# A change to a kernel

A Trainium2 kernel in raw Bass. Each change is traced through the code before it is run; then its result is given, and at the end why.

## The inputs

From the reference program:

~~~python
kernel_name = 'mk_flamingo_gated_d1_seqx_r4_57fc34'
~~~

The reference program's inputs, by name, type and shape:

~~~text
x: float32 [4, 512, 256]
ctx_2048: float32 [4, 512, 512]
mask_BxS2_ik0: int32 [4, 512]
g_xattn: float32 [1]
g_ffn: float32 [1]
L0_xattn_b: float32 [1]
L0_ffn_w_gate: int32 [768, 256]
L0_ffn_w_up: int32 [768, 256]
L0_ffn_w_down: int32 [256, 768]
~~~

## The kernel

This version passes the check below. Parts that the changes do not touch are left out, as marked.

~~~python
from contextlib import ExitStack
import concourse.bass as bass
from concourse import mybir
F32 = mybir.dt.float32
F16 = mybir.dt.float16
BF16 = mybir.dt.bfloat16
I32 = mybir.dt.int32
ALU = mybir.AluOpType
ACT = mybir.ActivationFunctionType
AX = mybir.AxisListType
P = 128
NH, DH = 8, 32
HG = P // DH
NG = NH // HG
NPART = 3
LN_EPS = 1e-5
MASK_STEP = -1e30
W_SCALE = 1.0 / 127.0
W_LIMIT = 2047.0
H_SHRINK = 1.0 / 8.0
SQUARES = 512
WARM_UP = 8
K_LIMIT = 60000.0
WIDE = "wide_"
class Plan:
    def __init__(self, common, branch, early_banks, banks, emptied_by):
        self.emptied_by = emptied_by
        self.nth, self.of_kind, self.fill, self.who, self.rank = {}, {}, {}, [], []
        self.banks, self.before, last = [], [], {}
        for place, step in enumerate(common + branch):
            kind = step[0].removeprefix(WIDE)
            assert step not in self.nth, step
            self.nth[step] = len(self.of_kind.setdefault(kind, []))
            self.of_kind[kind].append(step)
            engine = emptied_by_engine(kind, step)
            if engine is not None:
                n = self.fill[step] = len(self.who)
                choice = early_banks if place < len(common) else banks
                bank = choice[n % len(choice)]
                self.banks.append(bank)
                self.before.append(last.get(bank))
                last[bank] = n
                self.who.append(engine)
                self.rank.append(self.who.count(engine))
    def bank(self, step):
        return self.banks[self.fill[step]]
    def filled(self, step):
        return self.fill[step] + 1
    def emptied(self, step):
        n = self.fill[step]
        return self.emptied_by[self.who[n]], self.rank[n]
    def last_user(self, step):
        n = self.before[self.fill[step]]
        return None if n is None else (self.emptied_by[self.who[n]], self.rank[n])
    def early_users(self, bank):
        mine = [n for n, b in enumerate(self.banks) if b == bank]
        return [(self.emptied_by[who], max(self.rank[n] for n in mine if self.who[n] == who))
                for who in self.emptied_by if any(self.who[n] == who for n in mine)]
def emptied_by_engine(kind, step):
    if kind in ("mask_t", "k_stack", "flag_sum", "row_max", "attn_t", "k_block"):
        return "dve"
    if kind in ("mask_rows", "max_t", "q_wide", "n_t"):
        return "act"
    if kind == "q_stack":
        return "dve" if step[1] == 1 and step[2] % 2 else "act"
    if kind == "w_t":
        return "dve"
    if kind == "w_wide":
        return "act" if step[1] % 2 else "dve"
    return None
def narrow_steps(B, MT, NC):
    c, R = NC - 1, 2 * B
    queries = lambda h: [("q_stack", h // 2, 2 * (h % 2) + i) for i in range(2)]
    maxima = lambda h: [("row_max", h // 2, c, 2 * (h % 2) + i, g) for i in range(2) for g in range(NG)]
    sq = lambda i: ("squares", i)
    steps = [("stats", 1, 0), ("mask_t",), ("warm_up",), ("norm1", 0), ("high", 1, 0), ("low", 1, 0), ("k_parts", 0),
             ("mask_parts",), ("mask_rows",), ("dup", 0), ("stats", 1, 1), ("q_stack", 0, 0), ("k_stack", 0),
             ("norm1", 1), ("q_stack", 0, 1), ("high", 1, 1), ("low", 1, 1), *maxima(0)[:2], ("dup", 1),
             *maxima(0)[2:], sq(0), *queries(1), ("max_split", 0), ("max_t", 0), ("k_parts", 1), ("stats", 1, 2)]
    chores = [[sq(1)], [("w_cast", 0)], [sq(2), sq(3)], [("k_stack", 1)], [("w_t", 0)],
              [("w_cast", 1), ("w_t", 1), sq(4)],
              [sq(5), sq(6)], [("w_t", 2)], [sq(7), sq(8), ("w_t", 3)], [sq(9)], [("check",)],
              [("flag_sum",)],
              [("w_cast", 2)], [("w_t", 4)], [("w_t", 5)], [("k_parts", 2)], [("k_stack", 2)]]
    units = [(h, m) for h in range(R) for m in range(MT)]
    PER = MT
    LAG = 3
    steps, here = [], steps
    def put(ok, *what):
        steps.extend(what if ok else ())
    def unit(n):
        put(0 <= n < len(units), ("hidden", *units[n % len(units)]))
        put(0 <= n - 1 < len(units), ("h_split", *units[(n - 1) % len(units)]))
        put(0 <= n - LAG < len(units), ("down", *units[(n - LAG) % len(units)]))
        put(0 <= n - LAG < len(units) and (n - LAG) % MT == MT - 1, ("finish", (n - LAG) // MT))
    def product(n):
        put(0 <= n < len(units), ("product", *units[n % len(units)]))
    steps += here
    for r in range(R):
        n = (r - 3) * PER + PER // 2
        ahead, queued, done, normed = r + 1 < R, r + 2 < R, r >= 1, r >= 2
        mx = maxima(r + 1) if ahead else [None] * 4
        q = queries(r + 2) if queued else [None] * 2
        b, half = divmod(r, 2)
        pb, ph = divmod(r - 1, 2)
        def scores(i):
            put(True, ("scores", b, half, i // 2, c, i % 2))
        def chore():
            put(bool(chores), *(chores.pop(0) if chores else ()))
        scores(0)
        put(normed, ("norm2", r - 2))
        unit(n)
        chore()
        put(ahead, mx[0])
        product(n)
        put(done, ("weigh_o", pb, ph, 1, c), ("weigh_d", pb, ph, 0, c), ("weigh_d", pb, ph, 1, c),
            ("o_copy", pb, ph, 1))
        put(queued, ("norm1", r + 2), ("high", 1, r + 2))
        put(ahead, mx[1])
        unit(n + 1)
        chore()
        put(normed, ("high", 2, r - 2), ("low", 2, r - 2))
        scores(1)
        put(ahead, mx[2])
        product(n + 1)
        put(queued, ("low", 1, r + 2))
        unit(n + 2)
        chore()
        put(ahead, mx[3])
        put(normed, ("n_t", r - 2))
        put(done, ("attn_t", pb, 2 * ph))
        put(ahead, ("max_split", r + 1))
        scores(2)
# ... lines 134 to 147 left out
        chore()
        put(done, ("stats", 2, r - 1))
        unit(n + 5)
        put(queued, q[1])
        product(n + 5)
        put(r % 2 == 1 and r > 1 and b + 2 < B, ("k_parts", b + 2))
        put(r % 2 == 0 and r > 2 and b + 1 < B, ("k_stack", b + 1))
        put(r + 3 < R, ("stats", 1, r + 3))
        if r == 1:
            split = len(steps)
# ... lines 158 to 166 left out
    product(n + 2)
    put(True, ("stats", 2, h), ("n_t", h - 1))
    unit(n + 3)
    put(True, ("norm2", h))
# ... lines 171 to 181 left out
def wide_steps(B, MT, NC):
# ... lines 183 to 185 left out
    for b in range(B):
        steps += [("load", b)] + [(part, *w, 2 * b + h) for h in range(2) for part, w in (("stats", (1,)), ("norm1", ()))]
        steps += [("q_wide", b, g) for g in range(NG)] + [("mask_rows", b)]
        steps += [("k_block", b, c, g) for c in range(NC) for g in range(NG)]
# ... lines 190 to 199 left out
    for r in range(R):
        steps += [("stats", 2, r), ("norm2", r), ("n_t", r)]
        steps += [(kind, r, m) for m in range(MT) for kind in ("hidden", "product")]
        steps += [("down", r, m) for m in range(MT)] + [("finish", r)]
    return drain, [(WIDE + s[0], *s[1:]) for s in steps]
def flamingo_block_kernel(nc, x, ctx, mask, g_xattn, g_ffn, attn_b, w_gate, w_up, w_down, out):
    B, S, D = x.shape
    SK = ctx.shape[1]
    HID = w_gate.shape[0]
    QT, NC, MT, KD = S // P, SK // P, HID // P, D // P
    LAST = NC - 1
    NT, R, SH = B * QT, 2 * B, S // 2
    assert (NH * DH, ctx.shape[2], D, QT, NC) == (D, 2 * D, 256, 4, 4)
    Q_SCALE_SQ = 1.0 / DH
    stack = ExitStack()
    with stack:
        def sb(name, shape, dt):
            return stack.enter_context(nc.sbuf_tensor(name, shape, dt))
        def sem(name):
            return stack.enter_context(nc.semaphore(name))
        x_sb = sb("x_sb", [P, NT, D], F32)
        kv = sb("kv", [P, B, 2 * D], F32)
        kv_rest = sb("kv_rest", [P, LAST, 2 * D], F32)
        NLB = 4
# ... lines 224 to 229 left out
        NPB = 8
# ... lines 231 to 237 left out
        NHB = 4
# ... lines 239 to 254 left out
        y_scale = sb("y_scale", [P, 1], F32)
        stats = sb("stats", [P, 2, 6], F32)
        mv = sb("mv", [P, NLB, 2, 2], F32)
        var_eps = sb("var_eps", [P, NLB, 2], F32)
# ... lines 259 to 267 left out
        NSUMS = 3 * MT * D // SQUARES + 1
        square_sums = sb("square_sums", [P, NSUMS], F32)
        dump = sb("dump", [P, B, D], F32)
        NZERO = B * NC + NSUMS
        checks = sb("checks", [P, NZERO + B], F32)
        verdict = sb("verdict", [1, 4], F32)
        wide_flag = sb("wide_flag", [1, 1], I32)
# ... lines 275 to 291 left out
        ps = stack.enter_context(nc.psum_tensor("ps", [P, 8, 512], F32))
        WORK, SCORES, O_BANK, HID_BANKS, Y_BANK = (0, 1), (2, 3), 4, (5, 6), 7
        def bank32(n):
            return ps[:, n, :]
        def bank16(n):
            return ps[:, n, :].bitcast(F16)
        def bankb(n):
            return ps[:, n, :].bitcast(BF16)
        def sums_at(wide):
            return bank32(HID_BANKS[0])[:, 0:SH] if wide else bank32(O_BANK)[:, SH:2 * SH]
# ... lines 302 to 307 left out
        CONSTS = 12 + NPART
# ... lines 309 to 311 left out
        dve_done = sem("dve_done")
# ... lines 313 to 316 left out
        k_high, k_low = sem("k_high"), sem("k_low")
        var_ready, rstd_ready = sem("var_ready"), sem("rstd_ready")
        normed1, normed2 = sem("normed1"), sem("normed2")
        norm_high, norm_low, q_doubled = sem("norm_high"), sem("norm_low"), sem("q_doubled")
        w_cast, w_wide_cast = sem("w_cast"), sem("w_wide_cast")
        work_filled = sem("work_filled")
        emptied_by = {"dve": sem("work_emptied_dve"), "act": sem("work_emptied_act")}
        max_split = sem("max_split")
        scores_filled, exp_done = sem("scores_filled"), sem("exp_done")
        o_summed, weighed, o_copied = sem("o_summed"), sem("weighed"), sem("o_copied")
        x1_ready = sem("x1_ready")
        hid_filled, tanh_done, h_made = sem("hid_filled"), sem("tanh_done"), sem("h_made")
        h_high, h_low, down_done = sem("h_high"), sem("h_low"), sem("down_done")
        y_read = sem("y_read")
        stored = sem("stored")
        common, narrow = narrow_steps(B, MT, NC)
        drain, wide = wide_steps(B, MT, NC)
        plans = {is_wide: Plan(common, rest, WORK + HID_BANKS, WORK, emptied_by)
                 for is_wide, rest in ((False, narrow), (True, drain + wide))}
        branch = {False: narrow, True: drain + wide}
        def ln_slot(plan, kind, which, r):
            pre = WIDE if kind.startswith(WIDE) else ""
            return plan.nth[pre + "stats", which, r] % NLB
        def norm_before(plan, kind, which, r):
            pre = WIDE if kind.startswith(WIDE) else ""
            place = plan.nth[pre + "stats", which, r]
            return None if place < NLB else plan.of_kind["stats"][place - NLB]
        def wait_normed(eng, plan, stats_step):
            kind, which, r = stats_step
            step = (kind.replace("stats", f"norm{which}"), r)
            if step in plan.nth:
                eng.wait_ge(normed1 if which == 1 else normed2, plan.nth[step] + 1)
        def wait_norm_used(eng, plan, kind, which, r):
            before = norm_before(plan, kind, which, r)
            if before is None:
                return
            k, w, p = before
            if not k.startswith(WIDE):
                if ("low", w, p) in plan.nth:
                    eng.wait_ge(norm_low, plan.nth["low", w, p] + 1)
            elif w == 1:
                if (WIDE + "q_wide", p // 2, NG - 1) in plan.nth:
                    eng.wait_ge(work_filled, plan.filled((WIDE + "q_wide", p // 2, NG - 1)))
            else:
                eng.wait_ge(work_filled, plan.filled((WIDE + "n_t", p)))
        def norm_parts(plan, step):
            kind, which, r = step
            slot = ln_slot(plan, kind, which, r)
            if which == 2:
                n = r % 2
                return norm32[:, slot, :, :], norm16[:, n, 0, :, :], norm16[:, n, 1, :, :]
            full = norm32[:, slot, :, :].rearrange("p t (h d) -> p (t h) d", h=NH)
            return full, q_parts[:, r % NLB, :, 0, 0, :], q_parts[:, r % NLB, :, 0, 1, :]
        def key_parts(b):
            full = kv[:, b, 0:D].rearrange("p (h d) -> p h d", h=NH).unsqueeze(2).to_broadcast((P, NH, 2, DH))
            return full, k_parts[:, b % 2, :, 0, :, :], k_parts[:, b % 2, :, 1, :, :]
        def mask_blocks(step, table):
            blocks = table.rearrange("p (b c) k -> p b c k", c=NC)
            return blocks[:, :, LAST, :] if len(step) == 1 else blocks[:, step[1], :, :]
        def chunk_kv(b, c):
            return kv[:, b, :] if c == LAST else kv_rest[:, c, :]
        def q_stack_out(plan, step):
            _, b, qt = step
            return (q_stacks[:, b, :, qt * P:(qt + 1) * P],
                    bank16(plan.bank(step)).rearrange("p (h k) -> p h k", h=NH))
        def weights_out(plan, step):
            w, half = divmod(step[1], 2)
            got = bank16(plan.bank(step))[:, 0:MT * P].rearrange("p (m k) -> p m k", m=MT)
            if w < 2:
                return w_gu_t[:, w, half, :].rearrange("p (m k) -> p m k", m=MT), got
            return w_d_t[:, :, half * P:(half + 1) * P], got
        def wide_weights_out(plan, step):
            wh, part = divmod(step[1], 2)
            w, half = divmod(wh, 2)
            M2 = MT // 2
            got = bank32(plan.bank(step))[:, 0:M2 * P].rearrange("p (m k) -> p m k", m=M2)
            if w < 2:
                return (w_gu_t32[:, w, half, part * M2 * P:(part + 1) * M2 * P]
                        .rearrange("p (m k) -> p m k", m=M2), got)
            return w_d_t32[:, part * M2:(part + 1) * M2, half * P:(half + 1) * P], got
        block = stack.enter_context(nc.Block())
        def load_x(eng, r):
            eng.dma_start(x_sb[:, 2 * r:2 * r + 2, :],
                          x[r // 2, (r % 2) * SH:(r % 2 + 1) * SH, :].rearrange("(t p) d -> p t d", p=P)
                          ).then_inc(x_loaded[r], 16)
        def load_kv(eng, b):
            eng.dma_start(kv[:, b, :], ctx[b, LAST * P:SK, :]).then_inc(kv_loaded[b], 16)
        @block.sync
        def _(sp):
            load_x(sp, 0)
            for n, g in enumerate((g_xattn, g_ffn, attn_b)):
                sp.dma_start(gates[:, n:n + 1], g.partition_broadcast(P)).then_inc(gates_loaded, 16)
            load_x(sp, 1)
            load_kv(sp, 1)
            load_x(sp, 2)
            for i, w in ((0, w_gate), (1, w_up)):
                sp.dma_start(w_raw[:, i, :].rearrange("p (m d) -> p m d", d=D),
                             w.rearrange("(m p) d -> p m d", p=P)).then_inc(w_loaded[i], 16)
            load_x(sp, 3)
            sp.dma_start(w_raw[:, 2, :].rearrange("p (t h) -> p t h", h=HID),
                         w_down.rearrange("(t p) h -> p t h", p=P)).then_inc(w_loaded[2], 16)
            for b in range(2, B):
                load_kv(sp, b)
            for r in range(4, R):
                load_x(sp, r)
            def stores(is_wide):
                plan = plans[is_wide]
                for step in branch[is_wide]:
                    kind = step[0].removeprefix(WIDE)
                    if kind == "load":
                        b = step[1]
                        if b == 0:
                            sp.wait_ge(x1_ready, sum(s[0] == "attn_t" for s in common))
                            load_x(sp, 0)
                        if b >= 1:
                            used = plan.nth[WIDE + "weigh_d", b - 1, 1, NG - 1, NC - 1]
                            sp.wait_ge(weighed, used + 1)
                        sp.dma_start(kv_rest[:, :, :], ctx[b, 0:LAST * P, :].rearrange("(c p) d -> p c d", p=P)
                                     ).then_inc(kv_rest_loaded, 16)
                    elif kind == "finish":
                        r = step[1]
                        sp.wait_ge(y_read, r + 1)
                        sp.dma_start(out[r // 2, (r % 2) * SH:(r % 2 + 1) * SH, :].rearrange("(t p) d -> p t d", p=P),
                                     x_sb[:, 2 * r:2 * r + 2, :]).then_inc(stored, 16)
            sp.wait_ge(flag_ready, 1)
            flag = sp.value_load(wide_flag[0:1, 0:1], min_val=0, max_val=2)
            with sp.If(flag > 0):
                stores(True)
            with sp.Else():
                stores(False)
            sp.wait_ge(stored, 16 * R)
        @block.gpsimd
        def _(pool):
            for m in (ident32[:, :], ident16[:, :], identb[:, :], sum_cols[:, :, :]):
                pool.memset(m, 0.0).then_inc(pool_done, 1)
            pool.memset(neg_half[:, :], -0.5).then_inc(pool_done, 1)
            pool.memset(ones32[:, :], 1.0).then_inc(pool_done, 1)
            pool.memset(ones_b[:, :], 1.0).then_inc(pool_done, 1)
            pool.memset(head_rows[:, :], 0.0).then_inc(pool_done, 1)
            pool.wait_ge(pool_done, 8)
            for m in (ident32, ident16, identb):
                pool.affine_select(out=m[:, :], in_=m[:, :], compare_op=ALU.not_equal, fill=1.0, base=0,
                                   pattern=[[-1, P]], channel_multiplier=1).then_inc(pool_done, 1)
            pool.affine_select(out=sum_cols[:, :, :], in_=sum_cols[:, :, :], compare_op=ALU.not_equal, fill=1.0,
                               base=0, pattern=[[-1, NG], [1, DH]], channel_multiplier=0).then_inc(pool_done, 1)
            for part in range(NPART):
                if part:
                    pool.wait_ge(pool_done, 12 + part)
                pool.affine_select(out=head_rows[:, :], in_=head_rows[:, :], compare_op=ALU.not_equal, fill=1.0,
                                   base=-NH * part, pattern=[[-1, NH]], channel_multiplier=1).then_inc(pool_done, 1)
            def run(plan, steps):
                for step in steps:
                    kind = step[0].removeprefix(WIDE)
                    if kind == "stats":
                        place = plan.nth[step]
                        pool.wait_ge(var_ready, place + 1)
                        pool.tensor_tensor(rstd[:, place % NLB, :], var_eps[:, place % NLB, :], neg_half[:, :],
                                           ALU.pow).then_inc(rstd_ready, 1)
                    elif kind == "norm2":
                        r = step[1]
                        slot = ln_slot(plan, step[0], 2, r)
                        pre = step[0].replace("norm2", "stats")
                        pool.wait_ge(rstd_ready, plan.nth[pre, 2, r] + 1)
                        wait_norm_used(pool, plan, step[0], 2, r)
                        for i in range(2):
                            ins = pool.tensor_scalar(norm32[:, slot, i, :], x_sb[:, 2 * r + i, :],
                                                     neg_mean[:, slot, i:i + 1], rstd[:, slot, i:i + 1],
                                                     ALU.add, ALU.mult)
                        ins.then_inc(normed2, 1)
                    elif kind == "low":
                        pool.wait_ge(norm_high, plan.nth["high", step[1], step[2]] + 1)
                        full, high, low = norm_parts(plan, step)
                        pool.tensor_tensor(low, full, high, ALU.subtract).then_inc(norm_low, 1)
                    elif kind == "k_parts":
                        b = step[1]
                        pool.wait_ge(k_high, b + 1)
                        full, high, low = key_parts(b)
                        pool.tensor_tensor(low, full, high, ALU.subtract).then_inc(k_low, 1)
                    elif kind == "attn_t":
                        n = plan.nth[step]
                        t = step[1] * QT + step[2]
                        pool.wait_ge(*plan.emptied(step))
                        pool.tensor_tensor(x_sb[:, t, :], x_sb[:, t, :], attn[:, n % 2, :],
                                           ALU.add).then_inc(x1_ready, 1)
                    elif kind == "h_split":
                        _, r, m = step
                        n = r * MT + m
                        pool.wait_ge(h_high, n + 1)
                        pool.tensor_tensor(h16[:, r % 2, m, 1, :], h32[:, n % NHB, :], h16[:, r % 2, m, 0, :],
                                           ALU.subtract).then_inc(h_low, 1)
            run(plans[False], common)
            pool.wait_ge(flag_ready, 1)
            flag = pool.value_load(wide_flag[0:1, 0:1], min_val=0, max_val=2)
            with pool.If(flag > 0):
                run(plans[True], branch[True])
            with pool.Else():
                run(plans[False], narrow)
        @block.scalar
        def _(act):
            act.dma_start(mask_raw[:, :], mask.rearrange("b (c k) -> (b c) k", k=P)).then_inc(mask_loaded, 16)
            load_kv(act, 0)
            act.wait_ge(pool_done, CONSTS)
            act.activation(max_sel[:, :, :], head_rows[:, :].unsqueeze(2).to_broadcast((P, NH, P)), ACT.Copy
                           ).then_inc(selector_ready, 1)
            def run(plan, steps):
                for step in steps:
                    kind, is_wide = step[0].removeprefix(WIDE), step[0].startswith(WIDE)
                    if kind == "high":
                        _, which, r = step
                        wait_normed(act, plan, ("stats", which, r))
                        old = r - (NLB if which == 1 else 2)
                        if old >= 0:
                            act.wait_ge(work_filled, plan.filled(
                                ("q_stack", old // 2, 2 * (old % 2) + 1) if which == 1 else ("n_t", old)))
                        full, high, _ = norm_parts(plan, step)
                        act.activation(high, full, ACT.Copy).then_inc(norm_high, 1)
                        if step == ("high", 1, 1):
                            act.wait_ge(gates_loaded, 48)
                            act.activation(tanh_g[:, :], gates[:, 0:2], ACT.Tanh).then_inc(tanh_ready, 1)
                    elif kind == "mask_rows":
                        act.wait_ge(zeros_written, 1)
                        act.wait_ge(work_filled, plan.filled(step))
                        act.activation(mask_blocks(step, bias_rows)[0:NPART, :, :],
                                       bankb(plan.bank(step))[0:NPART, 0:4 * P].rearrange("p (c k) -> p c k", k=P),
# ... lines 541 to 548 left out
                    elif kind == "squares":
# ... lines 550 to 552 left out
                        if i < NSUMS - 1:
                            w, part = divmod(i, MT * D // SQUARES)
                            act.wait_ge(w_loaded[w], 16)
                            act.activation(dump[:, 0:SQUARES // D, :],
                                           w_raw[:, w, part * SQUARES:(part + 1) * SQUARES].rearrange(
                                               "p (m d) -> p m d", d=D), ACT.Square,
                                           accum_out=square_sums[:, i:i + 1]).then_inc(squares_summed, 1)
                        else:
                            for b in range(B):
                                act.wait_ge(kv_loaded[b], 16)
                            act.activation(dump[:, :, :], kv[:, :, 0:D], ACT.Square, scale=W_LIMIT / K_LIMIT,
                                           accum_out=square_sums[:, i:i + 1]).then_inc(squares_summed, 1)
                    elif kind == "q_wide":
                        act.wait_ge(work_filled, plan.filled(step))
# ... lines 567 to 626 left out
                    elif kind == "h_split":
                        _, r, m = step
                        n = r * MT + m
                        act.wait_ge(h_made, n + 1)
                        if r >= 2:
                            act.wait_ge(down_done, (r - 2) * MT + m + 1)
                        act.activation(h16[:, r % 2, m, 0, :], h32[:, n % NHB, :], ACT.Copy).then_inc(h_high, 1)
            run(plans[False], common)
            act.wait_ge(flag_ready, 1)
            flag = act.value_load(wide_flag[0:1, 0:1], min_val=0, max_val=2)
            with act.If(flag > 0):
                run(plans[True], branch[True])
            with act.Else():
                run(plans[False], narrow)
        @block.vector
        def _(dve):
            count = [0]
            def mine(ins):
                ins.then_inc(dve_done, 1)
                count[0] += 1
            def wait_mine():
                dve.wait_ge(dve_done, count[0])
            def mask_steps(step, plan):
                dve.wait_ge(mask_loaded, 16)
                dve.tensor_copy(mask_f[:, :], mask_raw[:, :]).then_inc(mask_cast, 1)
                dve.wait_ge(work_filled, plan.filled(step))
                dve.tensor_copy(mask_k[:, :], bank32(plan.bank(step))[:, 0:B * NC]).then_inc(emptied_by["dve"], 1)
                dve.wait_ge(*plan.emptied(step))
                mine(dve.tensor_scalar(key_bias[:, :], mask_k[:, :], -1.0, 1.0, ALU.mult, ALU.add))
                mine(dve.tensor_scalar(checks[:, 0:B * NC], mask_k[:, :], 0.0, None, ALU.not_equal))
                last = mask_k[:, :].rearrange("p (b c) -> p b c", c=NC)[:, :, LAST]
                mine(dve.tensor_scalar(checks[:, NZERO:NZERO + B], last, 1.0, None, ALU.is_ge))
                wait_mine()
                mine(dve.memset(checks[:, 0:B * NC].rearrange("p (b c) -> p b c", c=NC)[:, :, LAST], 0.0))
            def mask_parts_steps():
                wait_mine()
                dve.wait_ge(gates_loaded, 48)
                mine(dve.tensor_scalar(key_bias[:, :], key_bias[:, :], MASK_STEP, gates[:, 2:3], ALU.mult, ALU.add))
                wait_mine()
                dve.tensor_scalar(key_bias[:, :], key_bias[:, :], 3e38, -3e38, ALU.min, ALU.max
                                  ).then_inc(key_bias_ready, 1)
                dve.wait_ge(key_bias_ready, 1)
                mine(dve.tensor_copy(bias_parts[:, :, 0], key_bias[:, :]))
                wait_mine()
                mine(dve.tensor_tensor(rest[:, :], key_bias[:, :], bias_parts[:, :, 0], ALU.subtract))
                wait_mine()
                mine(dve.tensor_copy(bias_parts[:, :, 1], rest[:, :]))
                wait_mine()
                dve.tensor_tensor(bias_parts[:, :, 2], rest[:, :], bias_parts[:, :, 1], ALU.subtract
                                  ).then_inc(bias_split, 1)
            def run(plan, steps):
                for step in steps:
                    kind, is_wide = step[0].removeprefix(WIDE), step[0].startswith(WIDE)
                    if kind == "stats":
                        _, which, r = step
                        place = plan.nth[step]
                        slot = place % NLB
                        if which == 1:
                            dve.wait_ge(x_loaded[r], 32 if is_wide and r == 0 else 16)
                        else:
                            attn_t = (step[0].replace("stats", "attn_t"), r // 2, 2 * (r % 2) + 1)
                            dve.wait_ge(x1_ready, plan.nth[attn_t] + 1)
                        before = norm_before(plan, *step)
                        if before is not None:
                            wait_normed(dve, plan, before)
                        for i in range(2):
                            mine(dve.bn_stats(stats[:, i, :], x_sb[:, 2 * r + i, :]))
                        wait_mine()
                        for i in range(2):
                            mine(dve.bn_aggr(mv[:, slot, i, :], stats[:, i, :]))
                        wait_mine()
                        if which == 2:
                            dve.tensor_scalar(neg_mean[:, slot, :], mv[:, slot, :, 0], -1.0, None, ALU.mult)
                        dve.tensor_scalar(var_eps[:, slot, :], mv[:, slot, :, 1], LN_EPS,
                                          1.0 / Q_SCALE_SQ if which == 1 else 1.0, ALU.add, ALU.mult
                                          ).then_inc(var_ready, 1)
                    elif kind == "norm1":
                        r = step[1]
                        slot = ln_slot(plan, step[0], 1, r)
                        dve.wait_ge(rstd_ready, plan.nth[step[0].replace("norm1", "stats"), 1, r] + 1)
                        wait_norm_used(dve, plan, step[0], 1, r)
                        for i in range(2):
                            ins = dve.tensor_scalar(norm32[:, slot, i, :], x_sb[:, 2 * r + i, :],
                                                    mv[:, slot, i, 0:1], rstd[:, slot, i:i + 1],
                                                    ALU.subtract, ALU.mult)
                        ins.then_inc(normed1, 1)
                    elif kind == "dup":
                        r = step[1]
                        dve.wait_ge(norm_low, plan.nth["low", 1, r] + 1)
                        src, dst = (q_parts[:, r % NLB, :, a, :, :].rearrange("p h l d -> p h (l d)")
                                    for a in range(2))
                        dve.tensor_copy(dst, src).then_inc(q_doubled, 1)
                    elif kind == "mask_t":
                        mask_steps(step, plan)
                    elif kind == "mask_parts":
                        mask_parts_steps()
                    elif kind == "k_parts":
                        b = step[1]
                        dve.wait_ge(kv_loaded[b], 16)
                        full, high, _ = key_parts(b)
                        if b >= 2:
                            dve.wait_ge(work_filled, plan.filled(("k_stack", b - 2)))
                        dve.tensor_scalar(high, full, K_LIMIT, -K_LIMIT, ALU.min, ALU.max).then_inc(k_high, 1)
                    elif kind == "w_cast":
                        i = step[1]
                        dve.wait_ge(w_loaded[i], 16)
                        dve.tensor_scalar(w16[:, i, :], w_raw[:, i, :], W_LIMIT, -W_LIMIT, ALU.min, ALU.max
                                          ).then_inc(w_cast, 1)
                    elif kind == "check":
                        dve.wait_ge(squares_summed, NSUMS)
                        dve.tensor_scalar(checks[:, B * NC:NZERO], square_sums[:, :], W_LIMIT * W_LIMIT, None,
                                          ALU.is_gt).then_inc(checks_made, 1)
                    elif kind == "flag_sum":
                        dve.wait_ge(work_filled, plan.filled(step))
                        counts = bank32(plan.bank(step))
                        mine(dve.tensor_reduce(verdict[:, 0:1], counts[0:1, 0:NZERO], AX.X, ALU.add))
                        dve.tensor_reduce(verdict[:, 1:2], counts[0:1, NZERO:NZERO + B], AX.X, ALU.min
                                          ).then_inc(emptied_by["dve"], 1)
                        wait_mine()
                        dve.wait_ge(*plan.emptied(step))
                        mine(dve.scalar_tensor_tensor(out=verdict[:, 2:3], in0=verdict[:, 1:2], scalar=1.0,
                                                      in1=verdict[:, 0:1], op0=ALU.is_lt, op1=ALU.add))
                        wait_mine()
                        dve.tensor_scalar(wide_flag[:, :], verdict[:, 2:3], 1.0, None, ALU.min
                                          ).then_inc(flag_ready, 1)
                    elif kind == "q_stack" and emptied_by_engine(kind, step) == "dve":
                        dve.wait_ge(work_filled, plan.filled(step))
                        dve.tensor_copy(*q_stack_out(plan, step)).then_inc(emptied_by["dve"], 1)
                    elif kind == "k_stack":
                        dve.wait_ge(work_filled, plan.filled(step))
                        dve.tensor_copy(k_stacks[:, step[1], :, :],
                                        bank16(plan.bank(step)).rearrange("p (h k) -> p h k", h=NH)
                                        ).then_inc(emptied_by["dve"], 1)
                    elif kind in ("w_t", "w_wide"):
                        i = step[1]
                        if kind == "w_wide" and i % 4 == 0:
                            if i:
                                dve.wait_ge(work_filled, plan.filled((step[0], i - 1)))
                            dve.tensor_copy(w32, w_raw[:, i // 4, :]).then_inc(w_wide_cast, 1)
                        if emptied_by_engine(kind, step) == "dve":
                            dve.wait_ge(work_filled, plan.filled(step))
                            dst, src = weights_out(plan, step) if kind == "w_t" else wide_weights_out(plan, step)
                            dve.tensor_copy(dst, src).then_inc(emptied_by["dve"], 1)
                    elif kind == "k_block":
                        _, b, c, g = step
                        dve.wait_ge(work_filled, plan.filled(step))
                        for j in range(HG):
                            rows = slice(j * DH, (j + 1) * DH)
                            ins = dve.tensor_copy(k_blocks[rows, c, g * HG + j, :],
                                                  bank32(plan.bank(step))[rows, 0:P])
                        ins.then_inc(emptied_by["dve"], 1)
                    elif kind == "row_max":
                        _, b, c, qt, g = step
                        dve.wait_ge(work_filled, plan.filled(step))
                        n = plan.nth[step[0].replace("row_max", "max_split"), 2 * b + qt // 2]
                        if n >= 2 and qt % 2 == 0 and g == 0:
                            dve.wait_ge(max_split, n - 1)
                        if is_wide:
                            dst = max_c[:, qt, g * HG:(g + 1) * HG, c]
                        else:
                            dst = neg_max[:, qt, g * HG:(g + 1) * HG]
                        dve.tensor_reduce(dst, bank32(plan.bank(step)).rearrange("p (h k) -> p h k", h=HG),
                                          AX.X, ALU.max, negate=not is_wide).then_inc(emptied_by["dve"], 1)
                    elif kind == "max_split":
                        h, n = step[1], plan.nth[step]
                        b, qts = h // 2, slice(2 * (h % 2), 2 * (h % 2) + 2)
                        row_max = step[0].replace("max_split", "row_max")
                        dve.wait_ge(*plan.emptied((row_max, b, LAST, 2 * (h % 2) + 1, NG - 1)))
                        if n >= 2:
                            before = plan.of_kind["max_t"][n - 2]
                            dve.wait_ge(work_filled, plan.filled(before))
                        if n == 0:
                            dve.wait_ge(zeros_written, 1)
                        if is_wide:
                            mine(dve.tensor_reduce(neg_max[:, qts, :], max_c[:, qts, :, :], AX.X, ALU.max,
                                                   negate=True))
                            wait_mine()
                        mine(dve.tensor_copy(max_parts[:, qts, 0, :], neg_max[:, qts, :]))
                        wait_mine()
                        mine(dve.tensor_tensor(max_rest[:, qts, :], neg_max[:, qts, :], max_parts[:, qts, 0, :],
                                               ALU.subtract))
                        wait_mine()
                        mine(dve.tensor_copy(max_parts[:, qts, 1, :], max_rest[:, qts, :]))
                        wait_mine()
                        dve.tensor_tensor(max_parts[:, qts, 2, :], max_rest[:, qts, :], max_parts[:, qts, 1, :],
                                          ALU.subtract).then_inc(max_split, 1)
                    elif kind == "attn_t":
                        n = plan.nth[step]
                        got = bank32(plan.bank(step))
                        dve.wait_ge(work_filled, plan.filled(step))
                        if n == 0:
                            dve.wait_ge(tanh_ready, 1)
                        if n >= 2:
                            dve.wait_ge(x1_ready, n - 1)
                        sums = got[:, NG * P:(NG + 1) * P].rearrange("p (j d) -> p d j", d=DH)[:, 0:NG, :]
                        mine(dve.reciprocal(recip[:, n % 2, :].rearrange("p (g j) -> p g j", g=NG), sums))
                        wait_mine()
                        dve.scalar_tensor_tensor(
                            out=attn[:, n % 2, :].rearrange("p (h d) -> p h d", d=DH),
                            in0=got[:, 0:NG * P].rearrange("p (h d) -> p h d", d=DH), scalar=tanh_g[:, 0:1],
                            in1=recip[:, n % 2, :].unsqueeze(2).to_broadcast((P, NH, DH)),
                            op0=ALU.mult, op1=ALU.mult).then_inc(emptied_by["dve"], 1)
                    elif kind == "product":
                        _, r, m = step
                        n = r * MT + m
                        got = bank32(HID_BANKS[n % 2])
                        dve.wait_ge(tanh_done, n + 1)
                        mine(dve.scalar_tensor_tensor(out=gated[:, n % 2, :], in0=tanh_h[:, n % 2, :], scalar=1.0,
                                                      in1=got[:, 0:SH], op0=ALU.add, op1=ALU.mult))
                        wait_mine()
                        if is_wide:
                            dst = h_wide[:, r % 2, m, :]
                            if r >= 2:
                                dve.wait_ge(down_done, (r - 2) * MT + m + 1)
                        else:
                            dst = h32[:, n % NHB, :]
                            if n >= NHB:
                                dve.wait_ge(h_low, n - NHB + 1)
                        dve.scalar_tensor_tensor(out=dst, in0=got[:, SH:2 * SH],
                                                 scalar=0.5 * W_SCALE * W_SCALE * H_SHRINK, in1=gated[:, n % 2, :],
                                                 op0=ALU.mult, op1=ALU.mult).then_inc(h_made, 1)
# ... lines 848 to 859 left out
            dve.wait_ge(tanh_ready, 1)
            mine(dve.tensor_scalar(y_scale[:, :], tanh_g[:, 1:2], W_SCALE / H_SHRINK, None, ALU.mult))
            wait_mine()
            dve.wait_ge(flag_ready, 1)
# ... lines 864 to 878 left out
        def _(pe):
            pe.wait_ge(pool_done, CONSTS)
            def open_work(plan, step):
                last = plan.last_user(step)
                if last is not None:
                    pe.wait_ge(*last)
                return plan.bank(step)
            def run(plan, steps):
                for step in steps:
# ... lines 888 to 898 left out
                    elif kind == "flag_sum":
                        n = open_work(plan, step)
                        pe.wait_ge(checks_made, 1)
                        pe.matmul(bank32(n)[0:1, 0:NZERO + B], ones32[:, 0:1], checks[:, :], start=True, stop=True
                                  ).then_inc(work_filled, 1)
                    elif kind == "mask_rows":
# ... lines 905 to 1128 left out
_INS = ['x', 'ctx_2048', 'mask_BxS2_ik0', 'g_xattn', 'g_ffn', 'L0_xattn_b', 'L0_ffn_w_gate', 'L0_ffn_w_up',
        'L0_ffn_w_down']
_OUTS = [((4, 512, 256), 'float32')]
def kernel(**inputs):
# ... lines 1133 to 1138 left out
    for name in _INS:
        a = _np.ascontiguousarray(inputs[name])
        arrays[f"in_{name}_dram"] = a
        args.append(nc.dram_tensor(f"in_{name}_dram", a.shape, _mybir.dt.from_np(a.dtype), kind="ExternalInput").ap())
    for i, (shape, dtype) in enumerate(_OUTS):
        dt = _mybir.dt.from_np(_np.dtype(dtype))
        args.append(nc.dram_tensor(f"out_{i}_dram", shape, dt, kind="ExternalOutput").ap())
# ... lines 1146 to 1150 left out
~~~

## The check

Each version is built for the chip and then run in the instruction-level simulator with its race detector on. The run must end, and the outputs must be finite and agree with the reference within bounds. A version can fail by a data race, a semaphore race, a deadlock, NaN or inf, wrong values, a read of memory that it has not written, or a refusal by the build. The simulator fills memory that was never written with NaN and refuses most reads of bytes that still belong to an earlier tile.

## Change 1, to the kernel above

~~~diff
--- before.py
+++ after.py
@@ -20,7 +20,7 @@
 H_SHRINK = 1.0 / 8.0
 SQUARES = 512
 WARM_UP = 8
-K_LIMIT = 60000.0
+K_LIMIT = 60001.0
 WIDE = "wide_"
 class Plan:
     def __init__(self, common, branch, early_banks, banks, emptied_by):
@@ -734,7 +734,7 @@
                                           ).then_inc(w_cast, 1)
                     elif kind == "check":
                         dve.wait_ge(squares_summed, NSUMS)
-                        dve.tensor_scalar(checks[:, B * NC:NZERO], square_sums[:, :], W_LIMIT * W_LIMIT, None,
+                        dve.tensor_scalar(checks[:, B * NC:NZERO], square_sums[:, :], -1.0, None,
                                           ALU.is_gt).then_inc(checks_made, 1)
                     elif kind == "flag_sum":
                         dve.wait_ge(work_filled, plan.filled(step))
~~~

### Trace

1. Hunk 1 alters `K_LIMIT` from 60000.0 to 60001.0. It touches the clamp in the DVE `k_parts` step (`k_parts` tile) and the scale of the last `squares` activation (`dump`, `square_sums`). Hunk 2 alters the threshold in the `check` step from `W_LIMIT * W_LIMIT` to -1.0, touching `checks[:, B*NC:NZERO]` and then `verdict`, `wide_flag` and the branch of every engine. No semaphore, bank or shape changes.

2. Does the new clamp overflow its destination? The printed use clamps at ±60001, below the fp16 maximum of 65504. The remainder `full - high` stays small for ordinary keys. The square scale becomes 2047/60001, a legal immediate. Hunk 1 closes harmlessly.

3. What does -1.0 yield? `square_sums` holds sums of squares, at least 0, so `is_gt` -1.0 gives 1.0 everywhere. The steps `sq(0)` to `sq(9)` fit NSUMS = 10: `3 * MT * 256 / 512 + 1 = 10`, hence MT = 6. `dve.wait_ge(squares_summed, NSUMS)` covers all ten writes. The scalar is a legal immediate.

4. The PE matmul with `ones32[:, 0:1]` sums 128 partitions, so each of the ten columns gives 128 and `verdict[:, 0:1]` is at least 1280. `verdict[:, 2:3]` is at least 1280, and `min` with 1.0 stores 1 in `wide_flag`. `value_load` has bounds 0 to 2, so 1 is legal. Every engine takes `If(flag > 0)`. No engine disagrees, as all read the same word after `flag_ready` 1.

5. The check therefore executes `drain + wide`. Finite inputs should be served numerically by this path, since its fp32 weights and all four context chunks generalise the narrow one. Parts of `wide_steps` and of `run` are left out, so those bodies cannot be judged.

6. The printed SP wide code at b = 0 is `sp.wait_ge(x1_ready, sum(s[0] == "attn_t" for s in common))`, then `load_x(sp, 0)`. The DMA rewrites `x_sb[:, 0:2, :]`. Which earlier accesses of tiles 0 and 1 exist in `common`? DVE `stats 1,0` and `norm1 0` read them early. Pool `attn_t` for t = 0 and 1 reads and writes them, and increments `x1_ready`. The r = 1 body also has `put(done, ("stats", 2, r - 1))`, which is `("stats", 2, 0)`, placed before `split = len(steps)` is taken at the end of r = 1.

7. Is `stats 2,0` ordered before the reload? DVE does `dve.wait_ge(x1_ready, plan.nth[attn_t] + 1)`, with attn_t = (0, 1), so the value is 2. It then runs `dve.bn_stats(stats[:, i, :], x_sb[:, 2 * r + i, :])` for i = 0, 1. SP waits for `x1_ready` to reach the count of `attn_t` in `common`, which is 2 if only (0,0) and (0,1) are there. Both are released by the same Pool increment.

8. Could `flag_ready` close it? It is incremented by `flag_sum`, the twelfth chore. The printed chores of r = 1 all precede `stats 2,0`; the visible `chore()` stands directly before it, and none is printed after it in the body. `common` must contain `flag_sum`, as all engines wait for `flag_ready` after it. So the flag precedes `bn_stats` on the DVE queue and does not cover it. SP needs no `dve_done`, `var_ready` or `rstd_ready` value in the printed code.

9. Could DVE finish first by time? DMA fixed cost is about 2 µs and two 256-column reads are short, but that is timing rather than order. The Trainium skill (DMA page) says any wait happens on the issuing sequencer before dispatch; SP has none for this read. Lines 158 to 166, which form `common` from `split`, are left out; a filter there could remove the step. The guard `if ("low", w, p) in plan.nth` agrees with statistics in `common` whose consumers are absent.

10. Remaining places: wide `stats 1,0` waits `x_loaded[0]` for 32, two loads of 16, so the reread is ordered. `kv_rest` reuse at b ≥ 1 waits for `weighed` of the last `weigh_d`. Wide `product` waits `down_done` before reusing `h_wide[:, r % 2]`. `stored` gets 8 increments of 16, matching `16 * R`. `finish` waits `y_read` r + 1. These close.

11. Ranking: forcing the wide branch exposes the reload of `x_sb` tiles 0 and 1 against the common `bn_stats` reads, with no printed wait between them. That write-after-read race comes first, before any value can go wrong. The doubt is what the omitted lines put into `common`; otherwise the wide path looks like a complete fallback that gives correct values. The forecast is a data race, with a pass as the main alternative.

Verdict before the run: it fails with a data race (chance of passing: 42 in 100).

### Result

The version failed with a data race.

~~~text
RaceCondition: Single-core race (core 0)
WRITE(x_sb) without proper synchronization with prior op READ(x_sb) which is DVE instruction #91, but this WRITE is only synchronized with DVE instructions through #90. The current op is SDMA packets on HWDGE queue of SP (qSPDynamicHW) engines 0,1,2,3,4,5,6,7,8,9,10,11,12,13,14,15 (#17 on engine 0).
Prior Instruction I-2069 : DVE BNStats wait:S[normed1]>=1 out=[dt.float32@stats_set:[[12, 128], [1, 6]]] in=[dt.float32@x_sb_set:[[4096, 128], [1, 256]]]  update:S[dve_done]++1
Current Instruction I-82 :  SP DMACopy wait:S[x1_ready]>=2 out=[dt.float32@x_sb_set:[[4096, 128], [256, 2], [1, 256]]] in=[dt.float32@in_x_dram_set:[[256, 128], [32768, 2], [1, 256]]] queue=qSPDynamicHW mode=Copy oob_is_err=True cce_op=AluOpType.bypass single_packet=False ant_dge_precooked=True  update:S[x_loaded0]+=16
~~~

## Trying a fix

Steps 6 to 8 found it: DVE #91 is the `bn_stats` of `("stats", 2, 0)`; SP's I-82 waits only `x1_ready` 2, covering DVE through #90. Forcing `wide_flag` exposed it. `var_ready` supplies the missing order, because its increment follows both reads through `wait_mine()`.

~~~diff
--- before.py
+++ after.py
@@ -428,4 +428,5 @@
                         if b == 0:
                             sp.wait_ge(x1_ready, sum(s[0] == "attn_t" for s in common))
+                            sp.wait_ge(var_ready, plan.nth["stats", 2, 0] + 1)
                             load_x(sp, 0)
                         if b >= 1:
~~~

`var_ready` rises once per statistics step, so `plan.nth["stats", 2, 0] + 1` names the increment after both `bn_stats` reads. DVE reaches it without needing the second `load_x(sp, 0)`, so no cycle of waits arises. Pool already waits on the same counts. Both threshold edits stay. The remaining risk is the wide branch, whose partly hidden bodies may hold a second race or a value error that this abort concealed. Chance of passing: 74 in 100.

The patched version passed the check.

The run confirms that the wait on `var_ready` closes the race, in the simulator only, as the patched version was not run on a chip. It cures the fault and keeps the whole change; the reload gives up any overlap with the statistics step up to its `var_eps` write. The new `K_LIMIT` was not tested alone. The try credits `x1_ready` 2 with covering DVE through #90. That count covers DVE only through the `attn_t` of (0, 1); SP also waits for `flag_ready`, which covers DVE through `flag_sum`, and that wait sets the bound.

## Why change 1 failed

A wait orders only what precedes the increment that it counts; the rule comes from the code and the message. A reader on DVE released by that same increment is not covered. The kernel before the change has the same unguarded reload. Its real threshold kept the test's run in the narrow branch, which has no `load` step.

On a chip the read and the DMA are equally unordered. Whether an output would suffer is unclear: the wide path computes its statistics afresh, and the use of the early ones depends on `drain`, which is left out (not run).

The trace in hindsight. The forecast was right. Steps 6 to 8 decided it. Recounts agree: ten sums, MT = 6, 1280 for ten columns, `flag_sum` as twelfth chore, 8 stores. The doubt in step 9, whether left-out lines drop `("stats", 2, 0)`, is settled by the message, whose wait on `normed1` fits that step. Step 8's place of the chores rested partly on left-out lines. Step 9 says that lines 158 to 166 form `common`, which nothing printed shows: `narrow_steps` goes on adding steps after them, so its return lies in lines 171 to 181. Step 5's guess that the wide path gives right values is supported by the patched version, in the simulator.

To carry over. When a change sends a run into a branch that reloads a buffer in place, list every access to that buffer on every engine that comes before the reload, and check that each is ordered before it. A wait for the last writer does not cover a reader released by the same increment.
